# A change to a kernel

A Trainium2 kernel in raw Bass. Each change is traced through the code before it is run; then its result is given, and at the end why.

## The inputs

The reference program's inputs, by name, type and shape:

~~~text
x: float32 [2, 1024, 2048]
ctx_4096: float32 [2, 2048, 2048]
L0_xattn_x1_scale: float32 [1]
L0_xattn_x1_zp: float32 [1]
L0_xattn_x2_scale: float32 [1]
L0_xattn_x2_zp: float32 [1]
L0_ffn_codebooks: float32 [32, 128, 64]
L0_ffn_bias: float32 [2048]
L0_ffn_ln_weight: float32 [32]
L0_ffn_codes: int32 [32, 2048]
L0_ffn_centroids: int32 [32, 32]
~~~

## The kernel

This version passes the check below. Parts that the changes do not touch are left out, as marked.

~~~python
from contextlib import ExitStack
import numpy as np
import concourse.bass as bass
from concourse import mybir
ALU = mybir.AluOpType
ACT = mybir.ActivationFunctionType
AX = mybir.AxisListType
F32 = mybir.dt.float32
F16 = mybir.dt.float16
U8 = mybir.dt.uint8
I32 = mybir.dt.int32
P = 128
NB = 512
EPS = 1e-5
X_SCALE = 256.0
W_TOP = 2.0 ** 14
TINY = 2.0 ** -100
def wait(engine, semaphore, value):
    if not (isinstance(value, int) and value <= 0):
        engine.wait_ge(semaphore, value)
class Tile:
    def __init__(self, t, half=None, odd=None):
        self.t = t
        self.half = t // 2 if half is None else half
        self.odd = t % 2 if odd is None else odd
def xattn_ffn(nc, x, ctx, s1, z1, s2, z2, codebooks, bias, lnw, codes, centroids, out):
    B, S, D = x.shape
    K, N = ctx.shape[1], ctx.shape[2]
    C, J, SUB = codebooks.shape
    O = codes.shape[1]
    NCL = centroids.shape[1]
    T = B * S // P
    TB = T // B
    KP = K // (2 * P)
    KT = D // P
    OB = O // NB
    G = KT // 4
# ... lines 38 to 41 left out
    x1_dram = nc.dram_tensor("x1_spill", [T, P, D], F32).ap()
    xT_dram = nc.dram_tensor("x2T_spill", [T + 1, P, D], F32).ap()
    codes_dram = nc.dram_tensor("codes_u8", [OB, C, NB], U8).ap()
    cent_dram = nc.dram_tensor("centroids_u8", [C, NCL], U8).ap()
    with ExitStack() as es:
        def sb(name, shape, dt):
            return es.enter_context(nc.sbuf_tensor(name, shape, dt))
        def sem(name):
            return es.enter_context(nc.semaphore(name))
        r_big = sb("r_big", [P, 3 * KT * 2 * NB], F16)
        r_x = sb("r_x", [P, 2 * D], F32)
        r_x1 = sb("r_x1", [P, D], F32)
# ... lines 54 to 56 left out
        r_q1T = sb("r_q1T", [P, 2 * K], F16)
        w0 = sb("w0", [P, KT, 2, NB], F16)
        q1 = sb("q1", [P, K], U8)
        cbh = sb("cbh", [P, C, SUB], F16)
        cbl = sb("cbl", [P, C, SUB], F16)
        id16 = sb("id16", [P, P], F16)
        id32 = sb("id32", [P, P], F32)
        cw = sb("cw", [P, KT, 2 * NCL], F16)
# ... lines 65 to 71 left out
        sv = sb("sv", [P, 32], F32)
        q2 = r_big[:, 0:KP * 2 * N].rearrange("p (k e n) -> p k e n", k=KP, e=2)
        c8 = r_big[:, KP * 2 * N:].bitcast(U8).rearrange("p (k e n) -> p k e n", k=KP, e=2)
        codes0 = r_big[:, KP * 2 * N:KP * 2 * N + C * NB // 2].bitcast(U8)
        hot0 = [r_big[:, KP * 2 * N + C * NB // 2 + h * 2 * NB:][:, 0:2 * NB] for h in range(8)]
        xt = [r_x[:, 0:D], r_x[:, D:2 * D]]
        x1 = r_x1[:, :]
        x2 = r_x2[:, :]
        xT = r_xT[:, :].rearrange("p (v k t) -> p v k t", v=2, k=KT)
        stage = [region.rearrange("p (e n) -> p e n", e=2)
                 for region in (r_ctx[:, 0:N], r_ctx[:, N:2 * N], r_xT[:, :].bitcast(F32), r_x1[:, :])]
        q1T = [r_q1T[:, h * K:(h + 1) * K] for h in range(2)]
        cb32 = r_x1[:, :].rearrange("p (c s) -> p c s", c=C)
        codes32 = r_xT[0:C, :].bitcast(I32)
        cent32 = r_ctx[0:C, 0:NCL].bitcast(I32)
        codes8 = r_q1T[0:C, K:K + O // 2].bitcast(U8)
        cent8 = stats2[0:C, :, :].rearrange("p a b -> p (a b)").bitcast(U8)[:, 0:NCL]
        cent8_b = scores[:, :, :].rearrange("p a b -> p (a b)").bitcast(U8)[:, 0:C * NCL]
        cent_hot = r_q1T[:, K + O // 2:K + O // 2 + C * NCL]
        w123 = r_big[:, :].rearrange("p (w n) -> p w n", n=2 * NB)
        xo = [r_x[:, h * 3 * NB:(h + 1) * 3 * NB] for h in range(2)]
        y_u = r_x[:, 6 * NB:7 * NB]
        y_v = r_x[:, 7 * NB:8 * NB]
        bias_b = r_x1[:, :]
        xTin = [r_ctx[:, h * D:(h + 1) * D].bitcast(F16).rearrange("p (v k t) -> p v k t", v=2, k=KT)
                for h in range(2)]
        hot = [r_q1T[:, h * 2 * NB:(h + 1) * 2 * NB] for h in range(2)]
        code_g = [region.bitcast(U8) for region in (r_q1T[:, K:2 * K], r_xT[:, 0:D])]
        sm = [r_x2[:, h * T * NCL:(h + 1) * T * NCL].rearrange("p (t k) -> p t k", t=T) for h in range(3)]
        sm_col = [r_x2[:, 3 * T * NCL + h * T:3 * T * NCL + (h + 1) * T] for h in range(4)]
        def col(i, n=1):
            return sv[:, i:i + n]
# ... lines 104 to 106 left out
        eps_c, mhalf, lane = col(13), col(14), col(15)
        wmax, wscale, winv = col(16), col(17), col(18)
# ... lines 109 to 111 left out
        t1, fence = col(30), col(31)
        act_fence = sb("act_fence", [P, 4], F32)
        credits = sb("credits", [P, 4], F32)
        wpow = sb("wpow", [P, 2], F32)
        half_c = sb("half_c", [P, T], F32)
        ps = es.enter_context(nc.psum_tensor("ps", [P, 8, NB], F32))
        q_ps = ps[:, 4, :].bitcast(F16).rearrange("p (k t) -> p k t", k=KP)
        x_ps = [ps[:, 5, :], ps[:, 6, :]]
        s_ps = ps[:, 7, :]
        cw_ps = ps[:, 0:2, :].rearrange("p a b -> p (a b)").rearrange("p (k n) -> p k n", k=KT)
        w_ps = [ps[:, 4:6, :], ps[:, 6:8, :]]
        w0_ps = [ps[:, 0:2, :], ps[:, 3:5, :]]
        consts_loaded = sem("consts_loaded")
        cb_loaded = sem("cb_loaded")
        codes_loaded = sem("codes_loaded")
        cent_loaded = sem("cent_loaded")
        codes8_ready = sem("codes8_ready")
        cent8_ready = sem("cent8_ready")
        codes_stored = sem("codes_stored")
        cent_stored = sem("cent_stored")
        codes0_loaded = sem("codes0_loaded")
        cent_b_loaded = sem("cent_b_loaded")
        pool_consts = sem("pool_consts")
# ... lines 135 to 138 left out
        w_abs = sem("w_absmax")
        w_all = sem("w_absmax_all")
        w_scaled = sem("w_scale_steps")
        cbh_ready = sem("cbh_ready")
        cbl_ready = sem("cbl_ready")
        cent_hot_ready = sem("cent_hot_ready")
        cw_done = sem("cw_done")
        cw_ready = sem("cw_ready")
# ... lines 147 to 157 left out
        mv1_ready = sem("mv1_ready")
        ln1_var, ln1_rstd, ln1_scale, ln1_prod, ln1_ready = [
            sem(f"ln1_{n}") for n in ("var", "rstd", "scale", "prod", "ready")]
# ... lines 161 to 172 left out
        lo_ready = sem("lo_ready")
# ... lines 174 to 198 left out
        def stage_of(b, k, h):
            if b == 0:
                return k % 2 * 2 + h, k // 2 + 1
            return h, k + (KP // 2 + 1)
        def q2_by_dve(b, k, h):
            return h == 0 if b else k == KP - 1
        HALVES = [(b, k, h) for b in range(B) for k in range(KP) for h in range(2)]
        def q2_wait(engine, b, k, h):
            dve = q2_by_dve(b, k, h)
            upto = HALVES[:HALVES.index((b, k, h)) + 1]
            engine.wait_ge(q2_dve if dve else q2_act, sum(q2_by_dve(*i) == dve for i in upto))
        def q2_free(engine, k):
            if k < KP - 2:
                engine.wait_ge(q2_used, k + 1)
            else:
                engine.wait_ge(main_done, 4 * TB)
        W0_DVE = (3, 4, 6, 10, 12)
        def w0_wait(engine, c):
            dve = c in W0_DVE
            engine.wait_ge(w0_dve if dve else w0_act, sum((i in W0_DVE) == dve for i in range(c + 1)))
        def walk(engine, tile, first, last):
            pairs = (last - first + 1) // 2
            with engine.Fori(0, pairs) as i:
                tile(Tile(i * 2 + first, i + first // 2, first % 2))
                tile(Tile(i * 2 + (first + 1), i + (first + 1) // 2, (first + 1) % 2))
        @block.sync
        def _(sp):
            def load_x(t, h):
                cols = slice(h * D // 2, (h + 1) * D // 2)
                sp.dma_start(xt[t.odd][:, cols], x_v[t.t][:, cols]).then_inc(x_loaded[t.odd][h], 16)
            def load_ctx(b, k, h):
                if b == 0:
                    wait(sp, c8_ready, (k - 2) * 2 + h + 1 if k >= 2 else 0)
                else:
                    first = isinstance(k, int) and k == 0
                    sp.wait_ge(c8_ready, (KP - 2) * 2 + h + 1 if first else (KP + k - 1) * 2 + h + 1)
                i = stage_of(b, k, h)[0]
                sp.dma_start(stage[i], ctx_v[b][k, h]).then_inc(ctx_loaded[i], 16)
            load_x(Tile(0), 0)
            load_x(Tile(0), 1)
            for c, src in ((s1_c, s1), (s2_c, s2), (z1_c, z1), (z2_c, z2), (lnw_b[:, :], lnw)):
                sp.dma_start(c, src.partition_broadcast(P)).then_inc(consts_loaded, 16)
            sp.dma_start(codes32, codes).then_inc(codes_loaded, 16)
            sp.dma_start(cent32, centroids).then_inc(cent_loaded, 16)
            sp.dma_start(cb32, codebooks.rearrange("c j s -> j c s")).then_inc(cb_loaded, 16)
            sp.wait_ge(codes8_ready, 1)
            sp.dma_start(codes_dram.rearrange("b c n -> c b n"),
                         codes8.rearrange("c (b n) -> c b n", b=OB)).then_inc(codes_stored, 16)
            sp.wait_ge(cent8_ready, 1)
            sp.dma_start(cent_dram, cent8).then_inc(cent_stored, 16)
            load_ctx(0, 0, 0)
            load_ctx(0, 0, 1)
            sp.wait_ge(cent_stored, 16)
            sp.dma_start(cent8_b, cent_dram.rearrange("c k -> (c k)").partition_broadcast(P)).then_inc(cent_b_loaded, 16)
            for k in range(1, KP):
                load_ctx(0, k, 0)
                if k == 1:
                    sp.wait_ge(cbl_ready, 1)
                load_ctx(0, k, 1)
                if k == 2:
                    load_x(Tile(1), 0)
                    load_x(Tile(1), 1)
            def halves(t, more_x, at_once):
                for h in range(2):
                    sp.wait_ge(x1_written, t.t * 4 + (2 * h + 2))
                    if more_x:
                        load_x(Tile(t.t + 2, t.half + 1, t.odd), h)
                    store_x1(t, h)
                    if h == int(at_once) and not (isinstance(t.t, int) and t.t == 0):
                        store_xT(t, -1)
            def tile(t, more_ctx=False, more_x=True, at_once=False):
                if more_ctx:
                    load_ctx(1, t.t, 0)
                    load_ctx(1, t.t, 1)
                halves(t, more_x, at_once)
            def store_x1(t, h):
                cols = slice(h * D // 2, (h + 1) * D // 2)
                sp.dma_start(x1_dram[t.t][:, cols], x1[:, cols]).then_inc(x1_stored, 16)
            def load_xT(t):
                sp.dma_start(r_ctx[:, t.odd * D:(t.odd + 1) * D], xT_dram[t.t + 1]).then_inc(xT_loaded[t.odd], 16)
            def load_codes(g):
                odd = g.odd
                wait(sp, hot_ready, (g.t - 1) * 4)
                sp.dma_start(code_g[odd], codes_dram.rearrange("b (g c) n -> (b g) (c n)", c=8)[g.t + 4]
                             .partition_broadcast(P)).then_inc(group_loaded[odd], 16)
            def store_xT(t, d):
                sp.wait_ge(lo_ready, (t.t + d) * 4 + 4)
                sp.dma_start(xT_dram[t.t + (d + 1)], r_xT[:, :].bitcast(F32)).then_inc(xT_stored, 16)
            tile(Tile(0), more_ctx=True, at_once=True)
# ... lines 288 to 297 left out
            q2_wait(sp, 1, KP - 1, 1)
            sp.wait_ge(codes_stored, 16)
            sp.dma_start(codes0, codes_dram[0].rearrange("c n -> (c n)").partition_broadcast(P)).then_inc(codes0_loaded, 16)
            tile(Tile(14), more_x=False)
# ... lines 302 to 311 left out
            def load_x1(t, stored, blocks):
                wait(sp, out_stored[t.odd], stored)
                sp.dma_start(xo[t.odd][:, 0:len(blocks) * NB],
                             x1_dram[t.t][:, blocks[0] * NB:(blocks[-1] + 1) * NB]).then_inc(xo_loaded[t.odd], 16)
            def step2(t, products, stored, blocks, group=None):
                if group is not None:
                    load_codes(group)
                sp.wait_ge(y_done, products)
                load_xT(t)
                load_x1(t, stored, blocks)
            def store(t, n_out, blocks):
                for n, ob in enumerate(blocks):
                    sp.wait_ge(out_ready, n_out + n + 1)
                    sp.dma_start(out_v[t.t][:, ob * NB:(ob + 1) * NB], xo[t.odd][:, n * NB:(n + 1) * NB]).then_inc(out_stored[t.odd], 16)
# ... lines 326 to 357 left out
        def _(pool):
            nc.gpsimd.memset(id32[:, :], 0.0).then_inc(ids_cleared, 1)
            nc.gpsimd.memset(eps_c, EPS)
            nc.gpsimd.memset(mhalf, -0.5)
# ... lines 362 to 364 left out
            nc.gpsimd.iota(lane, [[0, 1]], base=0, channel_multiplier=1,
                           allow_small_or_imprecise_dtypes=True).then_inc(pool_consts, 1)
            pool.wait_ge(ids_cleared, 1)
            nc.gpsimd.affine_select(out=id32[:, :], in_=id32[:, :], compare_op=ALU.not_equal, fill=1.0, base=0,
                                    pattern=[[-1, P]], channel_multiplier=1).then_inc(id32_ready, 1)
            pool.wait_ge(pool_consts, 1)
            def ln1(t):
                pool.wait_ge(mv1_ready, t.t + 1)
                nc.gpsimd.tensor_tensor(v1, mv1[:, 1:2], eps_c, ALU.add).then_inc(ln1_var, 1)
                pool.wait_ge(ln1_var, t.t + 1)
                nc.gpsimd.tensor_tensor(r1, v1, mhalf, ALU.pow).then_inc(ln1_rstd, 1)
                pool.wait_ge(ln1_rstd, t.t + 1)
                wait(pool, q1_ready, t.t)
                nc.gpsimd.tensor_tensor(ab1[:, 0:2], r1.to_broadcast([P, 2]), rs_pm, ALU.mult).then_inc(ln1_scale, 1)
                pool.wait_ge(ln1_scale, t.t + 1)
                nc.gpsimd.tensor_tensor(t1, mv1[:, 0:1], ab1[:, 1:2], ALU.mult).then_inc(ln1_prod, 1)
                pool.wait_ge(ln1_prod, t.t + 1)
                nc.gpsimd.tensor_tensor(ab1[:, 2:3], t1, z1_c, ALU.add).then_inc(ln1_ready, 1)
            def ln2(t):
                pool.wait_ge(mv2_ready, t.t + 1)
                nc.gpsimd.tensor_tensor(v2, mv2[:, 1:2], eps_c, ALU.add).then_inc(ln2_var, 1)
                pool.wait_ge(ln2_var, t.t + 1)
                nc.gpsimd.tensor_tensor(r2, v2, mhalf, ALU.pow).then_inc(ln2_rstd, 1)
                pool.wait_ge(ln2_rstd, t.t + 1)
                wait(pool, x2_ready, t.t)
                nc.gpsimd.tensor_tensor(ab2[:, 0:2], r2.to_broadcast([P, 2]), xs_pm, ALU.mult).then_inc(ln2_scale, 1)
                pool.wait_ge(ln2_scale, t.t + 1)
                nc.gpsimd.tensor_tensor(ab2[:, 2:3], mv2[:, 0:1], ab2[:, 1:2], ALU.mult).then_inc(ln2_ready, 1)
            pool.wait_ge(scalars, 4)
            ln1(Tile(0))
            pool.wait_ge(w_abs, 1)
            nc.gpsimd.partition_all_reduce(wmax, wpow[:, 0:1], P, bass.bass_isa.ReduceOp.max).then_inc(w_all, 1)
            def tile(t):
                ln1(Tile(t.t + 1))
                ln2(t)
            ln1(Tile(1))
            ln2(Tile(0))
            walk(pool, tile, 1, 6)
            tile(Tile(7))
            tile(Tile(8))
            walk(pool, tile, 9, 14)
            ln2(Tile(15))
            pool.wait_ge(soft_var, 1)
            nc.gpsimd.tensor_tensor(sm_col[2], sm_col[1], half_c[:, :], ALU.pow).then_inc(soft_rstd, 1)
            pool.wait_ge(masks_part, 1)
            nc.gpsimd.partition_all_reduce(cmask[:, :], lnw_b[:, :], P, bass.bass_isa.ReduceOp.max).then_inc(masks_ready, 1)
        @block.scalar
        def _(act):
            def quantise(t):
                act.wait_ge(x_loaded[t.odd][0], t.half * 16 + 16)
                act.wait_ge(x_loaded[t.odd][1], t.half * 16 + 16)
                act.wait_ge(ln1_ready, t.t + 1)
                wait(act, q1_turned, t.t)
                nc.scalar.activation(q1[:, :], xt[t.odd], ACT.Identity, bias=ab1[:, 2:3],
                                     scale=ab1[:, 0:1]).then_inc(q1_ready, 1)
            def drain_q1T(t):
                act.wait_ge(q1_turned, t.t + 1)
                wait(act, main_done, t.t * 4 - 4)
                nc.scalar.activation(q1T[t.odd], ps[:, 4, :].bitcast(U8), ACT.Identity, bias=nz1).then_inc(q1T_ready, 1)
            def normalise(t):
                act.wait_ge(ln2_ready, t.t + 1)
                nc.scalar.activation(x2, x1, ACT.Identity, bias=ab2[:, 2:3], scale=ab2[:, 0:1]).then_inc(x2_ready, 1)
            def drain_hi(t, g):
                act.wait_ge(x2_turned, t.t * 4 + (g + 1))
                if g == 0:
                    wait(act, xT_stored, t.t * 16)
                nc.scalar.activation(xT[:, 0, 4 * g:4 * g + 4, :], x_ps[g % 2].rearrange("p (k t) -> p k t", k=4),
                                     ACT.Copy).then_inc(hi_ready, 1)
            def widen(b, k, h):
                act.wait_ge(c8_ready, (b * KP + k) * 2 + h + 1)
                if b == 1:
                    q2_free(act, k)
                cols = slice(h * N // 2, (h + 1) * N // 2)
                nc.scalar.activation(q2[:, k, :, cols], c8[:, k, :, cols], ACT.Identity, bias=nz2).then_inc(q2_act, 1)
            act.wait_ge(id32_ready, 1)
            nc.scalar.activation(id16[:, :], id32[:, :], ACT.Copy).then_inc(id16_ready, 1)
            act.wait_ge(scalars, 4)
            quantise(Tile(0))
            act.wait_ge(cbl_ready, 1)
            drain_q1T(Tile(0))
            act.wait_ge(cw_done, 1)
            nc.scalar.activation(cw[:, :, :], cw_ps, ACT.Copy).then_inc(cw_ready, 1)
            for k in range(KP):
                for h in range(2):
                    if not q2_by_dve(0, k, h):
                        widen(0, k, h)
                if k == 4:
                    quantise(Tile(1))
            act.wait_ge(codes_stored, 16)
            act.wait_ge(cw_done, 1)
            drain_q1T(Tile(1))
            def tile(t, last=False):
                before = Tile(t.t - 1, None if isinstance(t.t, int) else 0, 1 - t.odd)
                normalise(before)
                drain_hi(before, 0)
                drain_hi(before, 1)
                if not last:
                    quantise(Tile(t.t + 1, t.half + t.odd, 1 - t.odd))
                drain_hi(before, 2)
                drain_hi(before, 3)
                if not last:
                    drain_q1T(Tile(t.t + 1, t.half + t.odd, 1 - t.odd))
            tile(Tile(1))
            walk(act, tile, 2, 5)
            tile(Tile(6))
            mine = [(k, h) for k in range(KP) for h in range(2) if not q2_by_dve(1, k, h)]
            normalise(Tile(6))
            widen(1, *mine[0])
            drain_hi(Tile(6), 0)
            drain_hi(Tile(6), 1)
            widen(1, *mine[1])
            quantise(Tile(8))
            widen(1, *mine[2])
# ... lines 478 to 493 left out
            tile(Tile(15), last=True)
            def drain_w0(first, last):
                for c in range(first, last + 1):
                    if c not in W0_DVE:
                        act.wait_ge(w0_built, c + 1)
                        nc.scalar.activation(w0[:, c, :, :], w0_ps[c % 2], ACT.Copy).then_inc(w0_act, 1)
            drain_w0(0, 2)
            normalise(Tile(15))
# ... lines 502 to 507 left out
            drain_w0(12, 15)
            act.wait_ge(soft_shifted, 1)
            nc.scalar.activation(sm[0], sm[1], ACT.Exp).then_inc(soft_exp, 1)
            act.wait_ge(main_done, 4 * T)
            with act.Fori(0, 3) as i:
                for w in range(KT):
                    act.wait_ge(w_built, i * 16 + (w + 1))
                    nc.scalar.copy(act_fence[:, w % 4:w % 4 + 1], eps_c)
                    nc.scalar.activation(w123[:, bass.ds(i * 16 + w, 1), :].rearrange("p a n -> p (a n)"),
                                         w_ps[w % 2].rearrange("p a n -> p (a n)"),
                                         ACT.Copy).then_inc(w_drained, 1)
        @block.tensor
        def _(pe):
            def turn_q1(t):
                pe.wait_ge(q1_ready, t.t + 1)
                wait(pe, q1T_ready, t.t)
                pairs = q1[:, :].bitcast(F16)
                for k in range(KP):
                    mm = pe.transpose(q_ps[:, k, :], pairs[:, k * P:(k + 1) * P], id16[:, :])
                mm.then_inc(q1_turned, 1)
            def turn_x2(t, g):
                if g == 0:
                    pe.wait_ge(x2_ready, t.t + 1)
                if g >= 2:
                    pe.wait_ge(lo_ready, t.t * 4 + (g - 1))
                for k in range(4):
                    mm = pe.transpose(x_ps[g % 2][:, k * P:(k + 1) * P],
                                      x2[:, (4 * g + k) * P:(4 * g + k + 1) * P], id32[:, :])
                mm.then_inc(x2_turned, 1)
            def score(t):
                pe.wait_ge(lo_ready, t.t * 4 + 4)
                for k in range(KT):
                    pe.matmul(s_ps[:, 0:2 * NCL], xT[:, 0, k, :], cw[:, k, :], start=(k == 0), stop=False)
                for k in range(KT):
                    mm = pe.matmul(s_ps[:, 0:NCL], xT[:, 1, k, :], cw[:, k, 0:NCL], start=False, stop=(k == KT - 1))
                mm.then_inc(score_done, 1)
            def product(t, k, e, n):
                lhs = q1T[t.odd].rearrange("p (k t e) -> p k t e", k=KP, e=2)
                return pe.matmul(ps[:, n, :], lhs[:, k, :, e], q2[:, k, e, n * NB:(n + 1) * NB],
                                 start=(k == 0 and e == 0), stop=(k == KP - 1 and e == 1))
            USUAL = ((1, 7), (2, 7), (3, 4), (3, 7))
            LATE = ((2, 3), (3, 2), (3, 5), (4, 0))
            def tile(t, last=False, steps=USUAL):
                before = Tile(t.t - 1, 0, 1 - t.odd)
                pe.wait_ge(q1T_ready, t.t + 1)
                for n in range(4):
                    wait(pe, x1_written, t.t * 4 + (n - 3))
                    for k in range(KP):
                        if (n, k) == steps[0]:
                            turn_x2(before, 0)
                            turn_x2(before, 1)
                        if (n, k) == steps[1]:
                            turn_x2(before, 2)
                            turn_x2(before, 3)
                        if (n, k) == steps[2] and not last:
                            turn_q1(Tile(t.t + 1, 0, 1 - t.odd))
                        if last and (n, k) == (3, 6):
                            chunk_of_w0(0)
                        if (n, k) == steps[3]:
                            score(before)
                        for e in range(2):
                            mm = product(t, k, e, n)
                    mm.then_inc(main_done, 1)
                if steps[3] == (4, 0):
                    score(before)
            def tile_by_pairs(t, groups, between, ready):
                pe.wait_ge(q1T_ready, t.t + 1)
                for group in groups:
                    for n in range(4):
                        between(group[0], n)
                        if group[0] == 0:
                            wait(pe, x1_written, t.t * 4 + (n - 3))
                        for k in group:
                            if n % 2 == 0:
                                ready(k, n // 2)
                            for e in range(2):
                                mm = product(t, k, e, n)
                        if group[-1] == KP - 1:
                            mm.then_inc(main_done, 1)
                    if t.t == TB - 1 and group[-1] < KP - 1:
                        mm.then_inc(q2_used, len(group))
            def build(w, c, banks, one_hot, signal):
                for v, cb in ((0, cbh), (1, cbl)):
                    for e in range(2):
                        mm = pe.matmul(banks[e * SUB:(e + 1) * SUB, v, :], cb[:, 2 * c + e, :],
                                       one_hot[:, e * NB:(e + 1) * NB], start=True, stop=True)
                mm.then_inc(signal, 1)
            def chunk_of_w0(c):
                pe.wait_ge(hot0_ready, c + 1)
                if c == 0:
                    pe.wait_ge(x1_written, 4 * T - 2)
                if c == 1:
                    pe.wait_ge(x1_written, 4 * T)
                    pe.wait_ge(q1T_ready, T)
                if c >= 2:
                    w0_wait(pe, c - 2)
                build(c, c, w0_ps[c % 2], hot0[c % 8], w0_built)
            pe.wait_ge(id16_ready, 1)
            turn_q1(Tile(0))
            pe.wait_ge(cbh_ready, 1)
            pe.wait_ge(cbl_ready, 1)
            pe.wait_ge(cent_hot_ready, 1)
            for k in range(KT):
                for v, cb in ((0, cbh), (1, cbl)):
                    for e in range(2):
                        mm = pe.matmul(cw_ps[e * SUB:(e + 1) * SUB, k, v * NCL:(v + 1) * NCL], cb[:, 2 * k + e, :],
                                       cent_hot[:, (2 * k + e) * NCL:(2 * k + e + 1) * NCL], start=True, stop=True,
                                       skip_group_check=True)
            mm.then_inc(cw_done, 1)
            def between_0(k, n):
                if n > 0:
                    return
                if k == 0:
                    pe.wait_ge(cw_ready, 1)
                if k == 6:
                    turn_q1(Tile(1))
            tile_by_pairs(Tile(0), [[k] for k in range(KP)], between_0, lambda k, h: q2_wait(pe, 0, k, h))
            tile(Tile(1), steps=LATE)
            walk(pe, tile, 2, 5)
            tile(Tile(6))
            def between_7(k, n):
                if (k, n) == (4, 0):
                    turn_x2(Tile(6), 0)
                    turn_x2(Tile(6), 1)
                if (k, n) == (6, 0):
                    turn_x2(Tile(6), 2)
                    turn_x2(Tile(6), 3)
                    turn_q1(Tile(8))
            tile_by_pairs(Tile(7), [[0], [1], [2], [3], [4], [5], [6, 7]], between_7, lambda k, h: None)
            score(Tile(6))
            def between_8(k, n):
                if (k, n) == (5, 0):
                    turn_x2(Tile(7), 0)
                    turn_x2(Tile(7), 1)
                if (k, n) == (6, 1):
                    turn_x2(Tile(7), 2)
                    turn_x2(Tile(7), 3)
                if (k, n) == (6, 2):
                    turn_q1(Tile(9))
            tile_by_pairs(Tile(8), [[0, 1, 2, 3], [4], [5], [6, 7]], between_8, lambda k, h: q2_wait(pe, 1, k, h))
            score(Tile(7))
            tile(Tile(9), steps=LATE)
            walk(pe, tile, 10, 13)
            tile(Tile(14))
            tile(Tile(15), last=True)
            def y_block(xin, w, bank, before_k=None):
                for k in range(KT):
                    if before_k is not None:
                        before_k(k)
                    pe.matmul(ps[:, bank, :], xin[:, 0, k, :], w(k, 0), start=(k == 0), stop=False)
                    pe.matmul(ps[:, bank, :], xin[:, 0, k, :], w(k, 1), start=False, stop=False)
                    mm = pe.matmul(ps[:, bank, :], xin[:, 1, k, :], w(k, 0), start=False, stop=(k == KT - 1))
                mm.then_inc(y_done, 1)
            def w0_part(k, v):
                return w0[:, k, v, :]
            def build_w0(k):
                for c in range(1 if k == 0 else k + 2, min(k + 3, KT)):
                    chunk_of_w0(c)
                if k == 6:
                    turn_x2(Tile(15), 0)
                    turn_x2(Tile(15), 1)
                if k == 9:
                    turn_x2(Tile(15), 2)
                    turn_x2(Tile(15), 3)
                if k == 13:
                    score(Tile(15))
                w0_wait(pe, k)
# ... lines 675 to 685 left out
                    def between(k, i=i, j=j):
                        if k < 6 or k % 3:
                            return
                        c = k // 3 - 2
                        pe.wait_ge(hot_ready, i * 16 + (4 * j + c + 1))
                        pe.wait_ge(w_drained, i * 16 + (4 * j + c + 1))
                        build(None, 4 * j + c, w_ps[c % 2], hot[c % 2], w_built)
                    y_block(xTin[t.odd], w0_part, t.odd, between)
            for t in (Tile(14), Tile(15)):
                pe.wait_ge(xT_loaded[t.odd], 16 * 8)
                pe.wait_ge(y_biased, t.t - 1)
                y_block(xTin[t.odd], w0_part, t.odd)
            pe.wait_ge(w_drained, 2 + 3 * KT)
            with pe.Fori(0, T // 2) as i:
                for j in range(2):
# ... lines 701 to 706 left out
        def _(dve):
            def bn1(t):
                for n in range(4):
                    if n % 2 == 0:
                        dve.wait_ge(x_loaded[t.odd][n // 2], t.half * 16 + 16)
                    bn = nc.vector.bn_stats(stats1[:, n, :], xt[t.odd][:, n * NB:(n + 1) * NB])
                bn.then_inc(st1_done, 1)
                dve.wait_ge(st1_done, t.t + 1)
                nc.vector.memset(fence, 0.0)
                nc.vector.bn_aggr(mv1, stats1[:, :, :]).then_inc(mv1_ready, 1)
            def quantise_ctx(b, k, h):
                i, n = stage_of(b, k, h)
                dve.wait_ge(ctx_loaded[i], n * 16)
                if b == 1:
                    if isinstance(k, int):
                        q2_wait(dve, 0, k, h)
                    else:
                        dve.wait_ge(q2_act, k * 2 + (h + 1))
                slot = c8[:, k, :, :] if isinstance(k, int) else c8[:, bass.ds(k, 1), :, :].rearrange("p a e n -> p (a e) n")
                nc.vector.tensor_scalar(slot[:, :, h * N // 2:(h + 1) * N // 2], stage[i], rs[:, 1:2], z2_c,
                                        ALU.mult, ALU.add).then_inc(c8_ready, 1)
            def residual(t, n):
                cols = slice(n * NB, (n + 1) * NB)
                dve.wait_ge(main_done, t.t * 4 + (n + 1))
                if n == 0:
                    wait(dve, x1_stored, t.t * 32)
                    wait(dve, x2_ready, t.t)
                nc.vector.scalar_tensor_tensor(x1[:, cols], ps[:, n, :], ss, xt[t.odd][:, cols],
                                               ALU.mult, ALU.add).then_inc(x1_written, 1)
                dve.wait_ge(x1_written, t.t * 4 + (n + 1))
                bn = nc.vector.bn_stats(stats2[:, n, :], x1[:, cols])
                if n == 3:
                    bn.then_inc(st2_done, 1)
                    dve.wait_ge(st2_done, t.t + 1)
                    nc.vector.memset(fence, 0.0)
                    nc.vector.bn_aggr(mv2, stats2[:, :, :]).then_inc(mv2_ready, 1)
            def drain_lo(t, g):
                dve.wait_ge(hi_ready, t.t * 4 + (g + 1))
                nc.vector.tensor_tensor(xT[:, 1, 4 * g:4 * g + 4, :], x_ps[g % 2].rearrange("p (k t) -> p k t", k=4),
                                        xT[:, 0, 4 * g:4 * g + 4, :], ALU.subtract).then_inc(lo_ready, 1)
            def keep_score(t):
                dve.wait_ge(score_done, t.t + 1)
                nc.vector.tensor_copy(score_lo[:, :], s_ps[:, NCL:2 * NCL]).then_inc(score_lo_out, 1)
                dve.wait_ge(score_lo_out, t.t + 1)
                where = scores[:, t.t, :] if isinstance(t.t, int) else scores[:, bass.ds(t.t, 1), :].rearrange("p a k -> p (a k)")
                nc.vector.tensor_tensor(where, s_ps[:, 0:NCL], score_lo[:, :], ALU.add).then_inc(score_kept, 1)
            def widen(b, k, h):
                dve.wait_ge(c8_ready, (b * KP + k) * 2 + h + 1)
                if b == 1:
                    q2_free(dve, k)
                cols = slice(h * N // 2, (h + 1) * N // 2)
                nc.vector.tensor_scalar(q2[:, k, :, cols], c8[:, k, :, cols], nz2, None, ALU.add).then_inc(q2_dve, 1)
            dve.wait_ge(consts_loaded, 16 * 5)
            nc.vector.reciprocal(rs, sv[:, 0:2]).then_inc(scalars, 1)
            nc.vector.tensor_tensor(ss, s1_c, s2_c, ALU.mult)
            nc.vector.tensor_scalar(sv[:, 7:9], sv[:, 2:4], -1.0, None, ALU.mult).then_inc(scalars, 1)
            dve.wait_ge(scalars, 2)
            nc.vector.tensor_copy(rs_pm[:, 0:1], rs[:, 0:1]).then_inc(scalars, 1)
            nc.vector.tensor_scalar(rs_pm[:, 1:2], rs[:, 0:1], -1.0, None, ALU.mult).then_inc(scalars, 1)
            dve.wait_ge(codes_loaded, 16)
            nc.vector.tensor_copy(codes8, codes32).then_inc(codes8_ready, 1)
            dve.wait_ge(cent_loaded, 16)
            nc.vector.tensor_copy(cent8, cent32).then_inc(cent8_ready, 1)
            bn1(Tile(0))
            dve.wait_ge(cb_loaded, 16)
            nc.vector.tensor_reduce(wpow[:, 0:1], cb32, AX.XY, ALU.max, apply_absolute_value=True).then_inc(w_abs, 1)
            dve.wait_ge(w_all, 1)
            nc.vector.tensor_scalar(wpow[:, 1:2], wmax, TINY, None, ALU.max).then_inc(w_scaled, 1)
            dve.wait_ge(w_scaled, 1)
            nc.vector.tensor_scalar(wpow[:, 0:1].bitcast(I32), wpow[:, 1:2].bitcast(I32), 0x7F800000, None,
                                    ALU.bitwise_and).then_inc(w_scaled, 1)
            dve.wait_ge(w_scaled, 2)
            nc.vector.tensor_scalar(winv, wpow[:, 0:1], 1.0 / (W_TOP * X_SCALE), None, ALU.mult)
            nc.vector.reciprocal(wpow[:, 1:2], wpow[:, 0:1]).then_inc(w_scaled, 1)
            dve.wait_ge(w_scaled, 3)
            nc.vector.tensor_scalar(wscale, wpow[:, 1:2], W_TOP, None, ALU.mult).then_inc(w_scaled, 1)
            dve.wait_ge(w_scaled, 4)
            nc.vector.tensor_scalar(cbh[:, :, :], cb32, wscale, None, ALU.mult).then_inc(cbh_ready, 1)
            dve.wait_ge(cbh_ready, 1)
            nc.vector.scalar_tensor_tensor(cbl[:, :, :].rearrange("p c s -> p (c s)"), r_x1[:, :], wscale,
                                           cbh[:, :, :].rearrange("p c s -> p (c s)"),
                                           ALU.mult, ALU.subtract).then_inc(cbl_ready, 1)
            dve.wait_ge(cent_b_loaded, 16)
            dve.wait_ge(pool_consts, 1)
            nc.vector.tensor_scalar(cent_hot, cent8_b, lane, None, ALU.is_equal).then_inc(cent_hot_ready, 1)
            for k in range(KP):
                quantise_ctx(0, k, 0)
                quantise_ctx(0, k, 1)
                if k == 4:
                    bn1(Tile(1))
            widen(0, 7, 0)
            widen(0, 7, 1)
            dve.wait_ge(c8_ready, 2 * KP)
            for n in range(4):
                residual(Tile(0), n)
            quantise_ctx(1, 0, 0)
            quantise_ctx(1, 0, 1)
            def tile(t, more_ctx=False, last=False):
                before = Tile(t.t - 1, 0, 1 - t.odd)
                if not last:
                    bn1(Tile(t.t + 1, t.half + t.odd, 1 - t.odd))
                residual(t, 0)
                drain_lo(before, 0)
                drain_lo(before, 1)
                if more_ctx:
                    quantise_ctx(1, t.t, 0)
                residual(t, 1)
                drain_lo(before, 2)
                drain_lo(before, 3)
                if more_ctx:
                    quantise_ctx(1, t.t, 1)
                residual(t, 2)
                keep_score(before)
                residual(t, 3)
            walk(dve, lambda t: tile(t, more_ctx=True), 1, 6)
            bn1(Tile(8))
            widen(1, 0, 0)
            widen(1, 1, 0)
            drain_lo(Tile(6), 0)
            drain_lo(Tile(6), 1)
            quantise_ctx(1, 7, 0)
            widen(1, 2, 0)
            quantise_ctx(1, 7, 1)
            widen(1, 3, 0)
# ... lines 831 to 845 left out
            walk(dve, lambda t: tile(t), 9, 14)
            def hots0(first, last):
                for c in range(first, last + 1):
                    wait(dve, w0_built, c - 7)
                    nc.vector.tensor_scalar(hot0[c % 8], codes0[:, 2 * c * NB:(2 * c + 2) * NB], lane, None,
                                            ALU.is_equal).then_inc(hot0_ready, 1)
            def drain_w0(c):
                dve.wait_ge(w0_built, c + 1)
                nc.vector.tensor_copy(w0[:, c, :, :], w0_ps[c % 2]).then_inc(w0_dve, 1)
            residual(Tile(15), 0)
            drain_lo(Tile(14), 0)
# ... lines 857 to 882 left out
            def hot_chunk(w):
                cols = slice(2 * (w % 4) * NB, (2 * (w % 4) + 2) * NB)
                nc.vector.tensor_scalar(hot[w % 2], code_g[w // 4 % 2][:, cols], lane, None,
                                        ALU.is_equal).then_inc(hot_ready, 1)
            def first_hots():
                dve.wait_ge(group_loaded[0], 16)
                hot_chunk(0)
                hot_chunk(1)
            step = [0]
            def link(ins):
                step[0] += 1
                ins.then_inc(soft, 1)
                dve.wait_ge(soft, step[0])
            def over(c):
                return c.unsqueeze(2).to_broadcast([P, T, NCL])
# ... lines 898 to 933 left out
            def write(t, n_done, loaded, where):
                dve.wait_ge(xo_loaded[t.odd], loaded)
                nc.vector.tensor_tensor(where, y_v, where, ALU.add).then_inc(out_ready, 1)
            for t in (Tile(0), Tile(1)):
                write(t, t.t, 16, finish(t, t.t, 0, 0, 2 + t.odd, early=True))
            def four_tiles(i, last=False):
                for j in range(4):
                    for c in range(4):
                        w = 4 * j + c + 2
                        if last and w >= 16:
                            continue
                        if c == 2:
                            dve.wait_ge(group_loaded[(j + 1) % 2], i * 32 + ((j + 1) // 2 * 16 + 16))
                        dve.wait_ge(w_built, i * 16 + (w - 1))
                        hot_chunk(w)
                    t = Tile(i * 4 + (2 + j), i * 2 + (2 + j) // 2, j % 2)
                    write(t, t.t, t.half * 16 + 16, finish(t, t.t, 0, 0, t.odd))
# ... lines 951 to 962 left out
_INS = ["x", "ctx_4096", "L0_xattn_x1_scale", "L0_xattn_x1_zp", "L0_xattn_x2_scale", "L0_xattn_x2_zp",
        "L0_ffn_codebooks", "L0_ffn_bias", "L0_ffn_ln_weight", "L0_ffn_codes", "L0_ffn_centroids"]
def kernel(**inputs):
# ... lines 966 to 969 left out
    for name in _INS:
        a = np.ascontiguousarray(inputs[name])
        arrays[f"in_{name}"] = a
        args.append(nc.dram_tensor(f"in_{name}", a.shape, mybir.dt.from_np(a.dtype), kind="ExternalInput").ap())
    shape = np.shape(inputs["x"])
    args.append(nc.dram_tensor("out_0", shape, F32, kind="ExternalOutput").ap())
# ... lines 976 to 979 left out
~~~

## The check

Each version is built for the chip and then run in the instruction-level simulator with its race detector on. The run must end, and the outputs must be finite and agree with the reference within bounds. A version can fail by a data race, a semaphore race, a deadlock, NaN or inf, wrong values, a read of memory that it has not written, or a refusal by the build. The simulator fills memory that was never written with NaN and refuses most reads of bytes that still belong to an earlier tile.

## Change 1, to the kernel above

~~~diff
--- before.py
+++ after.py
@@ -81,13 +81,15 @@
         stage = [region.rearrange("p (e n) -> p e n", e=2)
                  for region in (r_ctx[:, 0:N], r_ctx[:, N:2 * N], r_xT[:, :].bitcast(F32), r_x1[:, :])]
         q1T = [r_q1T[:, h * K:(h + 1) * K] for h in range(2)]
-        cb32 = r_x1[:, :].rearrange("p (c s) -> p c s", c=C)
+        w0_flat = w0[:, :, :, :].rearrange("p k v n -> p (k v n)")
+        cb32_flat = w0_flat[:, 0:2 * C * SUB].bitcast(F32)
+        cb32 = cb32_flat.rearrange("p (c s) -> p c s", c=C)
         codes32 = r_xT[0:C, :].bitcast(I32)
         cent32 = r_ctx[0:C, 0:NCL].bitcast(I32)
-        codes8 = r_q1T[0:C, K:K + O // 2].bitcast(U8)
+        codes8 = w0_flat[0:C, 2 * C * SUB:2 * C * SUB + O // 2].bitcast(U8)
         cent8 = stats2[0:C, :, :].rearrange("p a b -> p (a b)").bitcast(U8)[:, 0:NCL]
         cent8_b = scores[:, :, :].rearrange("p a b -> p (a b)").bitcast(U8)[:, 0:C * NCL]
-        cent_hot = r_q1T[:, K + O // 2:K + O // 2 + C * NCL]
+        cent_hot = w0_flat[:, 2 * C * SUB + O // 2:2 * C * SUB + O // 2 + C * NCL]
         w123 = r_big[:, :].rearrange("p (w n) -> p w n", n=2 * NB)
         xo = [r_x[:, h * 3 * NB:(h + 1) * 3 * NB] for h in range(2)]
         y_u = r_x[:, 6 * NB:7 * NB]
@@ -118,7 +120,7 @@
         q_ps = ps[:, 4, :].bitcast(F16).rearrange("p (k t) -> p k t", k=KP)
         x_ps = [ps[:, 5, :], ps[:, 6, :]]
         s_ps = ps[:, 7, :]
-        cw_ps = ps[:, 0:2, :].rearrange("p a b -> p (a b)").rearrange("p (k n) -> p k n", k=KT)
+        cw_ps = ps[:, 5:7, :].rearrange("p a b -> p (a b)").rearrange("p (k n) -> p k n", k=KT)
         w_ps = [ps[:, 4:6, :], ps[:, 6:8, :]]
         w0_ps = [ps[:, 0:2, :], ps[:, 3:5, :]]
         consts_loaded = sem("consts_loaded")
@@ -240,7 +242,6 @@
                 sp.dma_start(c, src.partition_broadcast(P)).then_inc(consts_loaded, 16)
             sp.dma_start(codes32, codes).then_inc(codes_loaded, 16)
             sp.dma_start(cent32, centroids).then_inc(cent_loaded, 16)
-            sp.dma_start(cb32, codebooks.rearrange("c j s -> j c s")).then_inc(cb_loaded, 16)
             sp.wait_ge(codes8_ready, 1)
             sp.dma_start(codes_dram.rearrange("b c n -> c b n"),
                          codes8.rearrange("c (b n) -> c b n", b=OB)).then_inc(codes_stored, 16)
@@ -252,12 +253,11 @@
             sp.dma_start(cent8_b, cent_dram.rearrange("c k -> (c k)").partition_broadcast(P)).then_inc(cent_b_loaded, 16)
             for k in range(1, KP):
                 load_ctx(0, k, 0)
-                if k == 1:
-                    sp.wait_ge(cbl_ready, 1)
                 load_ctx(0, k, 1)
                 if k == 2:
                     load_x(Tile(1), 0)
                     load_x(Tile(1), 1)
+            sp.dma_start(cb32, codebooks.rearrange("c j s -> j c s")).then_inc(cb_loaded, 16)
             def halves(t, more_x, at_once):
                 for h in range(2):
                     sp.wait_ge(x1_written, t.t * 4 + (2 * h + 2))
@@ -392,13 +392,13 @@
                 nc.gpsimd.tensor_tensor(ab2[:, 2:3], mv2[:, 0:1], ab2[:, 1:2], ALU.mult).then_inc(ln2_ready, 1)
             pool.wait_ge(scalars, 4)
             ln1(Tile(0))
-            pool.wait_ge(w_abs, 1)
-            nc.gpsimd.partition_all_reduce(wmax, wpow[:, 0:1], P, bass.bass_isa.ReduceOp.max).then_inc(w_all, 1)
             def tile(t):
                 ln1(Tile(t.t + 1))
                 ln2(t)
             ln1(Tile(1))
             ln2(Tile(0))
+            pool.wait_ge(w_abs, 1)
+            nc.gpsimd.partition_all_reduce(wmax, wpow[:, 0:1], P, bass.bass_isa.ReduceOp.max).then_inc(w_all, 1)
             walk(pool, tile, 1, 6)
             tile(Tile(7))
             tile(Tile(8))
@@ -440,18 +440,13 @@
             nc.scalar.activation(id16[:, :], id32[:, :], ACT.Copy).then_inc(id16_ready, 1)
             act.wait_ge(scalars, 4)
             quantise(Tile(0))
-            act.wait_ge(cbl_ready, 1)
             drain_q1T(Tile(0))
-            act.wait_ge(cw_done, 1)
-            nc.scalar.activation(cw[:, :, :], cw_ps, ACT.Copy).then_inc(cw_ready, 1)
             for k in range(KP):
                 for h in range(2):
                     if not q2_by_dve(0, k, h):
                         widen(0, k, h)
                 if k == 4:
                     quantise(Tile(1))
-            act.wait_ge(codes_stored, 16)
-            act.wait_ge(cw_done, 1)
             drain_q1T(Tile(1))
             def tile(t, last=False):
                 before = Tile(t.t - 1, None if isinstance(t.t, int) else 0, 1 - t.odd)
@@ -465,6 +460,8 @@
                 if not last:
                     drain_q1T(Tile(t.t + 1, t.half + t.odd, 1 - t.odd))
             tile(Tile(1))
+            act.wait_ge(cw_done, 1)
+            nc.scalar.activation(cw[:, :, :], cw_ps, ACT.Copy).then_inc(cw_ready, 1)
             walk(act, tile, 2, 5)
             tile(Tile(6))
             mine = [(k, h) for k in range(KP) for h in range(2) if not q2_by_dve(1, k, h)]
@@ -547,7 +544,7 @@
                                  start=(k == 0 and e == 0), stop=(k == KP - 1 and e == 1))
             USUAL = ((1, 7), (2, 7), (3, 4), (3, 7))
             LATE = ((2, 3), (3, 2), (3, 5), (4, 0))
-            def tile(t, last=False, steps=USUAL):
+            def tile(t, last=False, steps=USUAL, extra=(None, None)):
                 before = Tile(t.t - 1, 0, 1 - t.odd)
                 pe.wait_ge(q1T_ready, t.t + 1)
                 for n in range(4):
@@ -561,8 +558,8 @@
                             turn_x2(before, 3)
                         if (n, k) == steps[2] and not last:
                             turn_q1(Tile(t.t + 1, 0, 1 - t.odd))
-                        if last and (n, k) == (3, 6):
-                            chunk_of_w0(0)
+                        if (n, k) == extra[0]:
+                            extra[1]()
                         if (n, k) == steps[3]:
                             score(before)
                         for e in range(2):
@@ -604,27 +601,29 @@
                 build(c, c, w0_ps[c % 2], hot0[c % 8], w0_built)
             pe.wait_ge(id16_ready, 1)
             turn_q1(Tile(0))
-            pe.wait_ge(cbh_ready, 1)
-            pe.wait_ge(cbl_ready, 1)
-            pe.wait_ge(cent_hot_ready, 1)
-            for k in range(KT):
-                for v, cb in ((0, cbh), (1, cbl)):
-                    for e in range(2):
-                        mm = pe.matmul(cw_ps[e * SUB:(e + 1) * SUB, k, v * NCL:(v + 1) * NCL], cb[:, 2 * k + e, :],
-                                       cent_hot[:, (2 * k + e) * NCL:(2 * k + e + 1) * NCL], start=True, stop=True,
-                                       skip_group_check=True)
-            mm.then_inc(cw_done, 1)
+            def centroid_weights():
+                pe.wait_ge(lo_ready, 4)
+                pe.wait_ge(cbh_ready, 1)
+                pe.wait_ge(cbl_ready, 1)
+                pe.wait_ge(cent_hot_ready, 1)
+                for k in range(KT):
+                    for v, cb in ((0, cbh), (1, cbl)):
+                        for e in range(2):
+                            mm = pe.matmul(cw_ps[e * SUB:(e + 1) * SUB, k, v * NCL:(v + 1) * NCL], cb[:, 2 * k + e, :],
+                                           cent_hot[:, (2 * k + e) * NCL:(2 * k + e + 1) * NCL], start=True, stop=True,
+                                           skip_group_check=True)
+                mm.then_inc(cw_done, 1)
             def between_0(k, n):
                 if n > 0:
                     return
-                if k == 0:
-                    pe.wait_ge(cw_ready, 1)
                 if k == 6:
                     turn_q1(Tile(1))
             tile_by_pairs(Tile(0), [[k] for k in range(KP)], between_0, lambda k, h: q2_wait(pe, 0, k, h))
-            tile(Tile(1), steps=LATE)
-            walk(pe, tile, 2, 5)
-            tile(Tile(6))
+            tile(Tile(1), steps=LATE[0:3] + (None,))
+            centroid_weights()
+            pe.wait_ge(cw_ready, 1)
+            tile(Tile(2), extra=((0, 4), lambda: score(Tile(0))))
+            walk(pe, tile, 3, 6)
             def between_7(k, n):
                 if (k, n) == (4, 0):
                     turn_x2(Tile(6), 0)
@@ -649,7 +648,7 @@
             tile(Tile(9), steps=LATE)
             walk(pe, tile, 10, 13)
             tile(Tile(14))
-            tile(Tile(15), last=True)
+            tile(Tile(15), last=True, extra=((3, 6), lambda: chunk_of_w0(0)))
             def y_block(xin, w, bank, before_k=None):
                 for k in range(KT):
                     if before_k is not None:
@@ -768,27 +767,30 @@
             dve.wait_ge(cent_loaded, 16)
             nc.vector.tensor_copy(cent8, cent32).then_inc(cent8_ready, 1)
             bn1(Tile(0))
-            dve.wait_ge(cb_loaded, 16)
-            nc.vector.tensor_reduce(wpow[:, 0:1], cb32, AX.XY, ALU.max, apply_absolute_value=True).then_inc(w_abs, 1)
-            dve.wait_ge(w_all, 1)
-            nc.vector.tensor_scalar(wpow[:, 1:2], wmax, TINY, None, ALU.max).then_inc(w_scaled, 1)
-            dve.wait_ge(w_scaled, 1)
-            nc.vector.tensor_scalar(wpow[:, 0:1].bitcast(I32), wpow[:, 1:2].bitcast(I32), 0x7F800000, None,
-                                    ALU.bitwise_and).then_inc(w_scaled, 1)
-            dve.wait_ge(w_scaled, 2)
-            nc.vector.tensor_scalar(winv, wpow[:, 0:1], 1.0 / (W_TOP * X_SCALE), None, ALU.mult)
-            nc.vector.reciprocal(wpow[:, 1:2], wpow[:, 0:1]).then_inc(w_scaled, 1)
-            dve.wait_ge(w_scaled, 3)
-            nc.vector.tensor_scalar(wscale, wpow[:, 1:2], W_TOP, None, ALU.mult).then_inc(w_scaled, 1)
-            dve.wait_ge(w_scaled, 4)
-            nc.vector.tensor_scalar(cbh[:, :, :], cb32, wscale, None, ALU.mult).then_inc(cbh_ready, 1)
-            dve.wait_ge(cbh_ready, 1)
-            nc.vector.scalar_tensor_tensor(cbl[:, :, :].rearrange("p c s -> p (c s)"), r_x1[:, :], wscale,
-                                           cbh[:, :, :].rearrange("p c s -> p (c s)"),
-                                           ALU.mult, ALU.subtract).then_inc(cbl_ready, 1)
-            dve.wait_ge(cent_b_loaded, 16)
-            dve.wait_ge(pool_consts, 1)
-            nc.vector.tensor_scalar(cent_hot, cent8_b, lane, None, ALU.is_equal).then_inc(cent_hot_ready, 1)
+            def codebooks_absmax():
+                dve.wait_ge(cb_loaded, 16)
+                nc.vector.tensor_reduce(wpow[:, 0:1], cb32, AX.XY, ALU.max, apply_absolute_value=True).then_inc(w_abs, 1)
+            def codebooks_hi():
+                dve.wait_ge(w_all, 1)
+                nc.vector.tensor_scalar(wpow[:, 1:2], wmax, TINY, None, ALU.max).then_inc(w_scaled, 1)
+                dve.wait_ge(w_scaled, 1)
+                nc.vector.tensor_scalar(wpow[:, 0:1].bitcast(I32), wpow[:, 1:2].bitcast(I32), 0x7F800000, None,
+                                        ALU.bitwise_and).then_inc(w_scaled, 1)
+                dve.wait_ge(w_scaled, 2)
+                nc.vector.tensor_scalar(winv, wpow[:, 0:1], 1.0 / (W_TOP * X_SCALE), None, ALU.mult)
+                nc.vector.reciprocal(wpow[:, 1:2], wpow[:, 0:1]).then_inc(w_scaled, 1)
+                dve.wait_ge(w_scaled, 3)
+                nc.vector.tensor_scalar(wscale, wpow[:, 1:2], W_TOP, None, ALU.mult).then_inc(w_scaled, 1)
+                dve.wait_ge(w_scaled, 4)
+                nc.vector.tensor_scalar(cbh[:, :, :], cb32, wscale, None, ALU.mult).then_inc(cbh_ready, 1)
+            def codebooks_lo():
+                dve.wait_ge(cbh_ready, 1)
+                nc.vector.scalar_tensor_tensor(cbl[:, :, :].rearrange("p c s -> p (c s)"), cb32_flat, wscale,
+                                               cbh[:, :, :].rearrange("p c s -> p (c s)"),
+                                               ALU.mult, ALU.subtract).then_inc(cbl_ready, 1)
+                dve.wait_ge(cent_b_loaded, 16)
+                dve.wait_ge(pool_consts, 1)
+                nc.vector.tensor_scalar(cent_hot, cent8_b, lane, None, ALU.is_equal).then_inc(cent_hot_ready, 1)
             for k in range(KP):
                 quantise_ctx(0, k, 0)
                 quantise_ctx(0, k, 1)
@@ -799,6 +801,7 @@
             dve.wait_ge(c8_ready, 2 * KP)
             for n in range(4):
                 residual(Tile(0), n)
+            codebooks_absmax()
             quantise_ctx(1, 0, 0)
             quantise_ctx(1, 0, 1)
             def tile(t, more_ctx=False, last=False):
@@ -818,7 +821,33 @@
                 residual(t, 2)
                 keep_score(before)
                 residual(t, 3)
-            walk(dve, lambda t: tile(t, more_ctx=True), 1, 6)
+            bn1(Tile(2))
+            residual(Tile(1), 0)
+            drain_lo(Tile(0), 0)
+            drain_lo(Tile(0), 1)
+            codebooks_hi()
+            quantise_ctx(1, 1, 0)
+            residual(Tile(1), 1)
+            drain_lo(Tile(0), 2)
+            drain_lo(Tile(0), 3)
+            codebooks_lo()
+            quantise_ctx(1, 1, 1)
+            residual(Tile(1), 2)
+            residual(Tile(1), 3)
+            bn1(Tile(3))
+            residual(Tile(2), 0)
+            keep_score(Tile(0))
+            drain_lo(Tile(1), 0)
+            drain_lo(Tile(1), 1)
+            quantise_ctx(1, 2, 0)
+            residual(Tile(2), 1)
+            drain_lo(Tile(1), 2)
+            drain_lo(Tile(1), 3)
+            quantise_ctx(1, 2, 1)
+            residual(Tile(2), 2)
+            keep_score(Tile(1))
+            residual(Tile(2), 3)
+            walk(dve, lambda t: tile(t, more_ctx=True), 3, 6)
             bn1(Tile(8))
             widen(1, 0, 0)
             widen(1, 1, 0)
~~~

### Trace

1. The hunks, in order.
 - Views: `cb32`, `codes8` and `cent_hot` move from r_x1 and r_q1T into `w0_flat`.
 - `cw_ps` moves from PSUM banks 0-1 to banks 5-6.
 - SP: the codebook load moves behind all ctx loads of batch 0; the wait on `cbl_ready` goes.
 - Pool: the all-reduce moves behind `ln1(1)` and `ln2(0)`.
 - ACT: waits on `cbl_ready` and `codes_stored` go; the `cw` copy moves behind `tile(Tile(1))`.
 - PE: `extra` argument; `centroid_weights()` after tile 1; `score(Tile(0))` at (0,4) of tile 2; walk 3..6.
 - DVE: codebook work is split into three functions; tiles 1 and 2 are unrolled; walk 3..6.

2. Sizes. The views imply D=2048, KT=16, KP=8, C=32, SUB=64, NCL=32, O=2048, T=16, TB=8. w0 has 16*2*512 = 16384 F16 per partition. cb32 takes 0..4095, codes8 4096..5119, cent_hot 5120..6143. They are disjoint and inside w0. `cb32_flat` is 2048 F32, matching the flattened cbh. Start addresses are multiples of 4 bytes, and no new memory is allocated.

3. Does the final w0 overwrite a live temporary? The first w0 drain waits on `w0_built`, which PE increments after tile 15's `chunk_of_w0(0)`. PE passed `cbl_ready` and `cent_hot_ready` and read cent_hot before that, so the DVE reads of cb32 and the PE reads of cent_hot are behind it. The codes8 store is awaited by SP at `sp.wait_ge(codes_stored, 16)` before loading codes0. The DVE wait on `codes0_loaded` is among lines left out.

4. Freed regions. stage[3] (r_x1) is first loaded for (0,1,1), with no codebook there any more, so dropping the `cbl_ready` wait is sound. q1T[1] no longer holds codes8 or cent_hot, so `drain_q1T(Tile(1))` needs neither `codes_stored` nor `cw_done`. q1T[0] never held them.

5. cent8 lies in stats2, which `residual(Tile(0))` now writes with no earlier DVE wait on `cent_b_loaded`. Can the cent8 DMA still be reading? SP waits for `cent_stored` 16 before issuing ctx (0,1,*), and DVE waits on those loads in `quantise_ctx(0, 1, h)`. So the read has ended. cent8_b lies in scores; its first overwriter is `keep_score(Tile(0))`, behind score_done 1, which is behind `cent_hot_ready`.

6. Tile 0. Banks 0-3 have no earlier user, so PE needs no `cw_ready`. turn_q1(1) at k=6 needs q1_ready 2, from ACT after widen k=4, which needs ln1_ready 2. Pool reaches `ln1(Tile(1))` right after ln1(0), and mv1_ready 2 comes from bn1(1) at k=4. x(1) is loaded at SP's k=2. No circle.

7. Pool's all-reduce: `ln2(Tile(0))` needs mv2_ready 1, from residual(0,3). Then w_abs comes from `codebooks_absmax()`, right after. That needs cb_loaded, issued once load (0,7,1) passed c8_ready 12. DVE reaches `codebooks_hi` only later, and Pool needs nothing from DVE beyond w_abs to raise w_all.

8. Tile 1, with steps (2,3), (3,2), (3,5), None. PE n=0..3 waits x1_written 1..4, all from tile 0. turn_x2(0,0) and (0,1) need x2_ready 1. residual(1,0) needs main_done 5, x1_stored 32 and x2_ready 1; then drain_lo(0,0) and (0,1) give lo_ready 2 before `codebooks_hi`. PE's (3,2) needs lo_ready 1 and 2: met. turn_q1(2) at (3,5) needs q1_ready 3; ACT quantises tile 2 after ln1_ready 3, which Pool gives after the all-reduce and mv1_ready 3, from bn1(2). PE ends tile 1 with main_done 8. `(n, k) == None` never matches, so score(0) is absent here.

9. DVE in tile 1: quantise_ctx(1,1,0) needs stage 0 count 6*16 = 96: four loads of batch 0, then (1,0,0) and (1,1,0). SP's load (1,1,0) waits c8_ready 17, from (1,0,0). residual(1,1) makes x1_written 6; drain_lo(0,2) and (0,3) make lo_ready 4; SP's store_xT(0) needs exactly that. The SP walk itself is left out.

10. Centroid matmuls write banks 5 and 6. Who else may touch them? x_ps[0] and x_ps[1], read by ACT's drain_hi and DVE's drain_lo of tile 0. `pe.wait_ge(lo_ready, 4)` covers both, because each lo follows its hi. The Trainium skill's PSUM page warns that two engines on one bank and quadrant collide even at different addresses; DVE is then at banks 2-3 and ACT at bank 4. Each output is 32 columns, start and stop both set, with no accumulation that a cleared bit could harm; k=0..7 fill bank 5, k=8..15 bank 6.

11. ACT's copy waits cw_done; ACT finished tile 1 with drain_q1T(2), whose q1_turned 3 precedes the centroid work. PE waits `cw_ready` before tile 2, so turn_x2(1,0) at (1,7) cannot hit bank 5 during the copy. `codebooks_lo` waits only cbh_ready, cent_b_loaded and pool_consts: no cycle through ACT.

12. Is xT of tile 0 intact at the late score(0)? ACT's drain_hi(1,0) waits x2_turned 5, which PE gives at (1,7), after score(0) at (0,4). The Trainium skill's TensorE page says matmuls complete in program order. DVE's lo waits hi_ready 5. SP's store is covered by xT_stored 16.

13. Is s_ps (bank 7) read before score(1)? score(1), at (3,7), waits lo_ready 8. DVE issues `keep_score(Tile(0))` before drain_lo(1,0), so 8 implies both score reads are past. This is the pairing an ordinary tile has.

14. Tile 2 liveness. bn1(3) needs x_loaded[1] 32: SP loads at x1_written 6 and 8, reached by residual(1,3). residual(2,0) needs main_done 9, x1_stored 64 and x2_ready 2; normalise(1) follows the cw copy. keep_score(0) needs score_done 1, given inside n=0. turn_x2(1,2) at (2,7) needs lo_ready 5, given after residual(2,0). quantise_ctx(1,2,0) needs load count 7, gated on c8_ready 19, which is (1,1,0). keep_score(1) needs score_done 2 at (3,7); PE gets there with x1_written 8 and lo_ready 8. All advance.

15. Walk 3..6 makes two trips: tiles 3,4 then 5,6, with halves 1,2 then 2,3. On DVE and PE each tile 1..6 occurs once. Tile 15 keeps `chunk_of_w0(0)` at (3,6). x1_written, lo_ready, c8_ready and score_done reach the same totals as before.

16. Values: scaling steps keep their waits w_scaled 1..4; wpow[:, 0:1] is read by Pool before w_all, then rewritten. cw is complete before the first score. The riskiest access is the centroid matmuls into banks 5-6, closed by `pe.wait_ge(lo_ready, 4)` before and `pe.wait_ge(cw_ready, 1)` after. No fault was found in printed lines; the forecast is a pass.

Verdict before the run: it passes the check (chance of passing: 88 in 100).

### Result

The version failed with a data race.

~~~text
RaceCondition: Single-core race (core 0)
WRITE(sv) without proper synchronization with prior op READ(sv) which is Pool instruction #14, but this WRITE is only synchronized with Pool instructions through #4.
Prior Instruction I-612 :  PL TensorTensor wait:S[mv1_ready]>=1 out=[dt.float32@sv_set+23:[[32, 128], [1, 1]]] in=[dt.float32@sv_set+20:[[32, 128], [1, 1]], dt.float32@sv_set+13:[[32, 128], [1, 1]]] op=AluOpType.add  update:S[ln1_var]++1
Current Instruction I-4199 : DVE BNStatsAggregate out=[dt.float32@sv_set+19:[[32, 128], [1, 2]]] in=[dt.float32@stats1_set:[[24, 128], [1, 24]]]  update:S[mv1_ready]++1
~~~

## Trying a fix

The write is DVE's `bn_aggr` into `mv1` (`sv` columns 19-20). The prior read is Pool #14 in `ln1(Tile(0))`, which adds `mv1[:, 1:2]` (column 20) and `eps_c` (column 13). The DVE write is ordered only through Pool #4. It is `bn1(Tile(1))`, at k == 4 of the batch 0 ctx loop. Before the change DVE had passed `w_all`, which Pool raised after `ln1(Tile(0))`. Moving `dve.wait_ge(w_all, 1)` into `codebooks_hi` removed that order. The repair must order both Pool reads, the add and the later `t1` product, before this aggregate. `ln1_ready` 1 covers them without moving codebook work back. `bn1(Tile(2))` and `bn1(Tile(3))` stay covered: `main_done` 4 and 8 follow `turn_q1` of tiles 1 and 2, hence `ln1_ready` 2 and 3. `mv2` is covered by `x2_ready`.

~~~diff
--- before.py
+++ after.py
@@ -796,4 +796,5 @@
                 quantise_ctx(0, k, 1)
                 if k == 4:
+                    dve.wait_ge(ln1_ready, 1)
                     bn1(Tile(1))
             widen(0, 7, 0)
~~~

The new wait puts both tile 0 reads of `mv1` before DVE's second aggregate. Pool reaches `ln1_ready` 1 from `scalars` 4 and `mv1_ready` 1, both given before the ctx loop, so no circle forms. The second increment needs `mv1_ready` 2 and so follows the wait: no semaphore race. The remaining risk is another order that `w_all` or `cbl_ready` supplied silently, perhaps in left-out lines; none was found in the printed ones. Chance of passing: 88 in 100.

The patched version passed the check.

The run confirms that the added wait closes the reported race and the check reports no second fault behind it; the patched version was not run on a chip. It is a cure and takes back no part of the change. It orders slightly more than the race needs: the four `bn_stats` of `bn1(Tile(1))`, which do not touch `mv1`, now wait for Pool too. Placed just before `bn_aggr`, the wait would spare them.

## Why change 1 failed

The rule comes from the Trainium skill's architecture page: engines run independently, and unsynchronised access to the same memory is a real hazard. Before the change the protection was indirect: Pool's all-reduce stood behind `ln1(Tile(0))`, whose own waits on `ln1_var` to `ln1_prod` put both `mv1` reads before it. The waits left to DVE before `bn1(Tile(1))` lead back to neither Pool read of `mv1`.

On a chip a late Pool would normalise tile 0 with tile 1's statistics. Five ctx steps make that unlikely in time, but nothing excludes it (not run).

The trace in hindsight. No step looked at who still reads `mv1` when `bn1(Tile(1))` writes it. Step 6 passed the place: "mv1_ready 2 comes from bn1(1) at k=4" and closed with "No circle", a liveness test only. Step 7 followed the moved all-reduce, again only for progress. Step 1 left the moved `dve.wait_ge(w_all, 1)` inside "codebook work is split", and no step listed what else that wait ordered.

The printed code shows the gap: `bn1` itself has no wait on any `ln1_` semaphore. In tiles 2 and later the preceding `residual` waits on `main_done`; `bn1(Tile(1))` has no residual before it. Step 16's "No fault was found" and its forecast therefore fall, and the patched version needed one wait there. The recounted semaphore values in steps 7, 8, 9 and 14 hold.

To carry over. When a cross-engine wait is removed or moved later, list every access that used to stand behind it, and check that each is still ordered, directly or through other waits, after the other engine's accesses that it conflicts with. A progress check of the same lines does not show this.
